# A change to a kernel

A Trainium2 kernel in raw Bass. Each change is traced through the code before it is run; then its result is given, and at the end why.

## The inputs

From the reference program:

~~~python
kernel_name = 'mk_early_fusion_d1_tok_img1024_r4_e8c935'
~~~

The reference program's inputs, by name, type and shape:

~~~text
x: float32 [32, 3, 64, 64]
txt: float32 [32, 32, 256]
L0_tok_ln1_w: float32 [768]
L0_tok_W: float32 [256, 768]
L0_tok_ln2_w: float32 [256]
L0_attn_Wq: float32 [256, 256]
L0_attn_bq: float32 [256]
L0_attn_Wk: float32 [256, 256]
L0_attn_bk: float32 [256]
L0_attn_Wv: float32 [256, 256]
L0_attn_bv: float32 [256]
L0_attn_Wo: float32 [256, 256]
L0_attn_bo: float32 [256]
L0_attn_Wks: float32 [256]
L0_attn_bks: float32 []
L0_ffn_shared_w1: float32 [256, 1024]
L0_ffn_shared_b1: float32 [1024]
L0_ffn_shared_w2: float32 [1024, 256]
L0_ffn_shared_b2: float32 [256]
L0_ffn_router_w: float32 [256, 8]
L0_ffn_router_b: float32 [8]
L0_ffn_exp_w1: float32 [8, 256, 1024]
L0_ffn_exp_b1: float32 [8, 1024]
L0_ffn_exp_w2: float32 [8, 1024, 256]
L0_ffn_exp_b2: float32 [8, 256]
~~~

## The kernel

This version passes the check below. Parts that the changes do not touch are left out, as marked.

~~~python
from contextlib import ExitStack
import numpy as np
import concourse.bass as bass
from concourse import mybir
F32 = mybir.dt.float32
BF16 = mybir.dt.bfloat16
F32R = mybir.dt.float32r
I32 = mybir.dt.int32
U32 = mybir.dt.uint32
ALU = mybir.AluOpType
ACT = mybir.ActivationFunctionType
AX = mybir.AxisListType
P = 128
# ... lines 14 to 18 left out
D = 256
KD = D // P
# ... lines 21 to 23 left out
FF = 1024
KF = FF // P
EXPERTS, TOP = 8, 2
EPS = 1e-5
TOKENS = IMAGES * SEQ
TILES = TOKENS // P
ROUNDS = 4
R_IMG = IMAGES // ROUNDS
R_TOK = R_IMG * SEQ
R_TILES = R_TOK // P
UNITS = 8
SLOT_TILES = TOP * TOKENS // P + EXPERTS - 1
ALL_TILES = TILES + SLOT_TILES
FIRST = TILES // 2
SORTED = FIRST + SLOT_TILES
ORDERS = EXPERTS + 2
RING = 2
W1_AT, W2_AT = 0, KD * FF
SPLIT = W2_AT + KF * D
# ... lines 43 to 49 stand in the diff
        self.engine, self.sem, self.n, self.base = engine, sem, 0, 0
    def ends(self, ins):
        ins.then_inc(self.sem, 1)
        self.n += 1
        return self
    def settled(self):
        self.engine.wait_ge(self.sem, self.base + self.n)
    def loop(self, i, first, per_round):
        self.base, self.n = first + i * per_round, 0
    def leave(self, first, per_round, rounds):
        assert self.n == per_round, (self.n, per_round)
        self.base, self.n = 0, first + per_round * rounds
def program(nc, a, out):
    ctx = ExitStack()
    with ctx:
        def sb(name, shape, dt=F32):
            return ctx.enter_context(nc.sbuf_tensor(name, shape, dt))
# ... lines 67 to 70 left out
        own = dram("own", [TOKENS, D])
        rows = dram("rows", [SLOT_TILES * P, D])
        ys = dram("ys", [SLOT_TILES * P, D])
        ps = ctx.enter_context(nc.psum_tensor("ps", [P, 8, 512], F32))
# ... lines 75 to 78 left out
        tri = sb("tri", [P, P], BF16)
        ones = sb("ones", [P, P], BF16)
        small = sb("small", [P, 64])
# ... lines 82 to 117 left out
        g_idf = sb("g_idf", [P, R_TILES, TOP])
        pick = sb("pick", [P, TOP, TILES, EXPERTS])
        gate = sb("gate", [P, TILES, TOP])
        cnt = sb("cnt", [P, TILES, EXPERTS], BF16)
        n_e = sb("n_e", [P, EXPERTS])
        n_cmp = sb("n_cmp", [P, EXPERTS, TILES])
        n_til = sb("n_til", [P, EXPERTS])
        one8 = sb("one8", [P, EXPERTS])
        end = sb("end", [P, EXPERTS])
        base = sb("base", [P, EXPERTS])
        where = sb("where", [P, TILES, EXPERTS])
        wsel = sb("wsel", [P, TILES, EXPERTS])
        slot_f = sb("slot_f", [P, TOP, TILES])
        slot_i = sb("slot_i", [P, TOP, TILES], I32)
        t_cmp = sb("t_cmp", [1, SLOT_TILES, EXPERTS - 1])
        order_f = sb("order_f", [1, ALL_TILES])
        at_f = sb("at_f", [1, ALL_TILES])
        need = sb("need", [1, ALL_TILES], I32)
        at = sb("at", [1, ALL_TILES], I32)
        t_alt = sb("t_alt", [1, SLOT_TILES, EXPERTS - 1])
        free_f = sb("free_f", [1, EXPERTS])
        free_i = sb("free_i", [1, 2, EXPERTS], I32)
        with ExitStack() as early:
            def sb_early(name, shape):
                return early.enter_context(nc.sbuf_tensor(name, shape, F32))
            px = sb_early("px", [P, ROUNDS, PD])
# ... lines 144 to 149 stand in the diff
                return middle.enter_context(nc.sbuf_tensor(name, shape, F32))
            qx = sb_middle("qx", [P, 2, KD, R_IMG, 2, SEQ])
            k_t = sb_middle("k_t", [P, 2, KD, R_TOK])
            v = sb_middle("v", [P, 2, R_IMG // 2, D])
        hp = sb("hp", [P, FF])
        hg = sb("hg", [P, FF])
        h_hi = sb("h_hi", [P, KF, P], F32R)
# ... lines 157 to 163 stand in the diff
        S = {n: sem(n) for n in (
            "c0_loaded", "c_loaded", "px0_loaded", "px_loaded", "tw_loaded", "tri_loaded", "w_loaded", "txt_loaded", "raw1_loaded", "raw2_loaded",
            "b1_0", "b1_1", "b2_0", "b2_1", "w_hi", "w_lo", "pad_set",
            "zeroed", "zero_set", "ones_set", "vec", "pool", "ve_tok", "rstd_tok", "ve_tail", "rstd_tail",
            "w_put", "pn_ready", "pn_tr", "pn_put", "tok_mm", "tok_taken", "tok_done",
            "ve_ready", "rstd_ready", "xn_ready", "xn_tr", "xn_put", "proj", "q_put", "k_put", "v_mm", "v_put",
            "scores", "logits", "shifted", "expd", "recip", "probs", "pr_tr", "pt_put", "av", "o_put",
            "wo_mm", "hb_ready", "h_new", "xf_ready", "xf_kept", "xf_tr", "xf_put", "rt_mm", "rt_read", "rt_lg", "rt_exp",
            "xf_stored", "rank_mm", "cnt_ready", "slots_ready", "scattered", "w1_ready", "w2_ready",
            "xs_loaded", "x_tr", "x_high", "x_put", "l1", "hp_ready", "gelu", "h_tr", "ht_hi", "ht_put", "l2", "y_ready",
# ... lines 174 to 176 left out
        SIDE_BANK = {"T": (6, 7, 6), "W": (7, 6, 7), "Q": (6, 7), "X": (6, 7, 6), "R": (7,), "K": (6, 7), "V": (6, 7)}
        def xn_puts(i, n):
            return KD * ((R_TILES + 1) * i + (n + 1 if n else 0))
        COMBINED = [j for b in range(FIRST) for j in (b, FIRST + b)]
        block = ctx.enter_context(nc.Block())
        C_LOADS = 8
        def weights_of(o):
            if o in (0, ORDERS - 1):
# ... lines 185 to 193 left out
        def _(sp):
            sp.dma_start(px[:, 0], a["patches"][0:P, :]).then_inc(S["px0_loaded"], 16)
            sp.dma_start(tw_t[:], a["tok_w"].rearrange("(k p) d -> p k d", p=P)).then_inc(S["tw_loaded"], 16)
            for i in range(1, ROUNDS):
                sp.dma_start(px[:, i], a["patches"][P * i:P * (i + 1), :]).then_inc(S["px_loaded"], 16)
            for n, name in enumerate(("wq", "wk", "wv", "wo")):
                sp.dma_start(w_t[:, n], a[name].rearrange("(k p) d -> p k d", p=P)).then_inc(S["w_loaded"], 16)
            for i in range(ROUNDS):
                sp.dma_start(h[:, R_TILES * i + 1:R_TILES * i + 3, :],
                             a["txt"].rearrange("b s d -> (b s) d")[2 * P * i:2 * P * (i + 1)]
# ... lines 204 to 214 stand in the diff
            def load(t, table, row, first=False):
                if not first:
                    sp.wait_ge(S["x_tr"], t)
                sp.dma_start(xs[:], table[bass.ds(row, 1)].rearrange("o p d -> (o p) d")).then_inc(S["xs_loaded"], 16)
# ... lines 219 to 226 stand in the diff
                load(FIRST + n, rows_t, n)
# ... lines 228 to 233 stand in the diff
            for n in range(4, FIRST):
                load(SORTED + n, own_t, FIRST + n)
            for n, j in enumerate(COMBINED):
                sp.wait_ge(S["combined"], n + 1)
                sp.dma_start(tile_rows(out, j), h[:, j, :]).then_inc(S["out_stored"], 16)
            sp.wait_ge(S["out_stored"], 16 * TILES)
        @block.gpsimd
        def _(pool):
# ... lines 242 to 244 left out
            g.memset(one8[:], 1.0).then_inc(S["ones_set"], 1)
            g.memset(pr[:], 0.0).then_inc(S["pool"], 1)
            g.memset(xn_t[:, :, :, SEQ:], 0.0).then_inc(S["ones_set"], 1)
            g.memset(order_f[:], 0.0).then_inc(S["ones_set"], 1)
            g.memset(at_f[:], 0.0).then_inc(S["ones_set"], 1)
            W_DST = ((raw[:, W1_AT:W2_AT].rearrange("p (k f) -> p k f", k=KD), S["raw1_loaded"]),
                     (raw[:, W2_AT:SPLIT].rearrange("p (k d) -> p k d", k=KF), S["raw2_loaded"]))
            def load_raw(o, layer):
                dst, loaded = W_DST[layer]
                g.dma_start(dst, weights_of(o)[layer].rearrange("(k p) c -> p k c", p=P)).then_inc(loaded, 16)
            def load_bias(o, layer):
                dst, loaded = ((b1s, b1_loaded), (b2s, b2_loaded))[layer]
                g.dma_start(dst[:, o % RING, :], weights_of(o)[2 + layer].partition_broadcast(P))\
                    .then_inc(loaded[o % RING], 16)
# ... lines 259 to 261 left out
            def high_part(dst, piece):
                g.tensor_scalar(dst(0), piece, 1.0, 0.0, ALU.mult, ALU.add).then_inc(S["w_hi"], 1)
            def low_part(dst, piece, n):
                pool.wait_ge(S["w_hi"], n + 1)
                g.tensor_tensor(dst(SPLIT), piece, dst(0).bitcast(F32), ALU.subtract).then_inc(S["w_lo"], 1)
            PIECES = SPLIT // PIECE
            def split_layer(o, layer):
                pool.wait_ge(W_DST[layer][1], 16 * (o + 1))
# ... lines 270 to 273 left out
                pool.wait_ge(S["w_lo"], PIECES * o + PIECES // 2 * (layer + 1))
            def tell_weights(o, layer):
                pool.wait_ge((b1_loaded, b2_loaded)[layer][o % RING], 16 * (o // RING + 1))
                pool.sem_inc((S["w1_ready"], S["w2_ready"])[layer], 1)
            def inverse_root(n, k, ready="ve_ready", done="rstd_ready", first=0):
                pool.wait_ge(S[ready], k)
                g.tensor_tensor(rstd[:, first:n], ve[:, first:n], half[:, first:n], ALU.pow).then_inc(S[done], 1)
# ... lines 281 to 294 left out
            def head_bias(i):
                pool.wait_ge(S["xn_ready"], R_TILES * (i + 1))
                for n in range(R_TILES):
                    h_n = h[:, R_TILES * i + n, :]
                    g.tensor_tensor(h_n, h_n, bo[:], ALU.add).then_inc(S["hb_ready"], 1)
            def multiply(n):
# ... lines 301 to 304 left out
                g.tensor_tensor(pr[:, n % 2, :, 0:SEQ], lg[:, n % 2],
                                rs[:, n % 2].unsqueeze(2).broadcast_to([2 * SEQ, 8, SEQ]), ALU.mult)\
# ... lines 307 to 313 left out
            for i in range(ROUNDS):
                before, after = i > 0, i + 1 < ROUNDS
                dst, piece = split_piece(0, i)
                for u in range(UNITS):
# ... lines 318 to 322 left out
                    if u == 3:
                        if i == 0:
                            for layer in range(2):
                                pool.wait_ge(W_DST[layer][1], 16)
                        high_part(dst, piece)
                    if u == 4:
                        low_part(dst, piece, i)
                    if before and u == 5:
                        tail_root(i - 1)
# ... lines 332 to 344 stand in the diff
            pool.wait_ge(S["xf_kept"], TILES)
            for j in range(TILES):
                for c in range(TOP):
                    g.indirect_dma_start(rows, bass.IndirectOffsetOnAxis(slot_i[:, c, j:j + 1], 0),
                                         xf[:, j, :], None).then_inc(S["scattered"], 16)
            for o in range(1, ORDERS):
                for layer in range(2):
                    if o >= RING:
                        gone = (S["hp_ready"], S["y_ready"])[layer]
                        if o == RING:
                            pool.wait_ge(gone, (2 - layer) * FIRST)
                        else:
                            e_ = o - RING - 1
                            done = pool.value_load(free_i[0:1, 1 - layer, e_:e_ + 1], min_val=FIRST,
                                                   max_val=2 * ALL_TILES)
                            pool.wait_ge(gone, done)
                            g.tensor_tensor(pad[0:1, o:o + 1], half[0:1, 0:1], half[0:1, 1:2], ALU.add)\
                                .then_inc(S["pad_set"], 1)
                        load_bias(o, layer)
                    split_layer(o, layer)
                    tell_weights(o, layer)
                    if o + 1 < ORDERS:
                        load_raw(o + 1, layer)
            pool.wait_ge(S["y_stored"], 16 * SLOT_TILES)
# ... lines 369 to 376 left out
        def _(act):
# ... lines 378 to 387 left out
            act.dma_start(rows.rearrange("(t p) d -> p t d", p=P)[:],
                          xf_s[:, 0, :].unsqueeze(1).broadcast_to([P, SLOT_TILES, D])).then_inc(S["zeroed"], 16)
            act.wait_ge(S["pool"], 2)
            s.activation(pad[0:1, 0:1], half[0:1, 0:1], ACT.Exp).then_inc(S["pad_set"], 1)
            act.wait_ge(S["ones_set"], 4)
# ... lines 393 to 419 left out
            def ffn_input(i, n):
                act.wait_ge(S["xf_tr"], R_TILES * i + n + 1)
                s.copy(xf_t[:, n].rearrange("p k c -> p (k c)"), ps[:, SIDE_BANK["X"][n], 0:KD * P])\
                    .then_inc(S["xf_put"], 1)
            def router_exp(i):
                act.wait_ge(S["rt_lg"], i + 1)
                s.activation(g_exp[:], g_lg[:], ACT.Exp).then_inc(S["rt_exp"], 1)
# ... lines 427 to 430 left out
            for i in range(ROUNDS):
                before, after = i > 0, i + 1 < ROUNDS
                for u in range(UNITS):
                    put(UNITS * i + u - 2)
                    exps(UNITS * i + u)
                    if u == 1:
                        if i > 1:
                            router_exp(i - 2)
# ... lines 439 to 442 left out
                            xn_tile(i + 1, n)
                    if after and u in (6, 7):
                        keys(i + 1, u - 6)
                    if before and u == 7:
                        for n in range(R_TILES):
                            ffn_input(i - 1, n)
# ... lines 449 to 457 stand in the diff
            def h_evac(t):
                for n in range(2):
                    act.wait_ge(S["h_tr"], 2 * t + n + 1)
                    s.copy(h_hi[:, 4 * n:4 * n + 4].rearrange("p k c -> p (k c)"), ps[:, 2 + n, :])\
                        .then_inc(S["ht_hi"], 1)
            def gelu(t):
# ... lines 464 to 480 stand in the diff
                gelu(t)
            t = ALL_TILES - 1
            h_evac(t - 1)
            gelu(t)
            h_evac(t)
        @block.vector
        def _(dve):
            e = nc.vector
            ch = Chain(dve, S["vec"])
            def variance(parts, i, sources):
                for c, src in enumerate(sources):
                    ch.ends(e.bn_stats(bn[:, parts * i + c, :], src))
            def pixels(i):
                return [px[:, i, PD // 2 * c:PD // 2 * (c + 1)] for c in range(2)]
            def settle(first, last, parts):
                ch.settled()
                for i in range(first, last):
                    ch.ends(e.bn_aggr(mv[:, i, :], bn[:, parts * i:parts * (i + 1), :]))
                ch.settled()
                e.tensor_scalar(ve[:, first:last], mv[:, first:last, 1], EPS, None, ALU.add)\
                    .then_inc(S["ve_tok"], 1)
            def scale_patches(i):
                e.tensor_scalar(pn[:, i, :], px[:, i, :], mv[:, i, 0:1], rstd[:, i:i + 1], ALU.subtract, ALU.mult)\
# ... lines 504 to 545 left out
            def spread(i, signal):
# ... lines 547 to 553 left out
                e.tensor_scalar(ve[:, 0:R_TILES], mv[:, 0:R_TILES, 1], EPS, None, ALU.add).then_inc(S[signal], 1)
            def normalise(i, dst, signal):
                for n in range(R_TILES):
                    e.tensor_scalar(dst[:, n, :], h[:, R_TILES * i + n, :], mv[:, n, 0:1], rstd[:, n:n + 1],
                                    ALU.subtract, ALU.mult).then_inc(S[signal], 1)
# ... lines 559 to 568 left out
            def shift(n):
# ... lines 570 to 578 left out
                e.tensor_tensor(lg[:, b], lg[:, b], mx[:, b].unsqueeze(2).broadcast_to([2 * SEQ, 8, SEQ]),
                                ALU.subtract).then_inc(S["shifted"], 1)
# ... lines 581 to 588 left out
            def select(i, g):
                dve.wait_ge(S["av"], UNITS * i + 4 * g + 4)
                reach(dve, S["wo_mm"], R_TILES * i)
                for k in range(KD):
                    o2 = ps[:, 4:6, :].rearrange("p c (a x) -> p (c a) x", a=2)[:, :, 2 * SEQ * k:2 * SEQ * (k + 1)]\
                        .rearrange("p b (a q) -> p b a q", a=2)
                    odd = o_odd[:, k].rearrange("p (b q) -> p b q", b=4)
                    reach(dve, S["o_put"], 8 * i + 4 * g + 2 * k - 2)
                    ch.ends(e.tensor_scalar(odd, o2[:, :, 1, :],
                                            parity[:, 1:2], vcols[:, 10 + k:11 + k], ALU.mult, ALU.add))
                    ch.settled()
                    for dst, at_q, n_q in (
                            (o_t[:, k, 0, 4 * IMG_TOK * g:4 * IMG_TOK * (g + 1)], 0, IMG_TOK),
                            (o_t[:, k, 1 + g, :], IMG_TOK, TXT_TOK)):
                        e.scalar_tensor_tensor(
                            dst.rearrange("p (b q) -> p b q", b=4), o2[:, :, 0, at_q:at_q + n_q], parity[:, 0:1],
                            odd[:, :, at_q:at_q + n_q], ALU.mult, ALU.add).then_inc(S["o_put"], 1)
            def residual(i, n):
                dve.wait_ge(S["hb_ready"], R_TILES * (i + 1))
                dve.wait_ge(S["wo_mm"], R_TILES * i + n + 1)
                h_n = h[:, R_TILES * i + n, :]
                e.tensor_tensor(h_n, ps[:, SIDE_BANK["W"][n], 0:D], h_n, ALU.add).then_inc(S["h_new"], 1)
            def tail_spread(i):
                dve.wait_ge(S["h_new"], R_TILES * (i + 1))
                spread(i, "ve_tail")
            def tail_normalise(i):
                dve.wait_ge(S["zeroed"], 16)
                dve.wait_ge(S["rstd_tail"], i + 1)
                reach(dve, S["xf_kept"], R_TILES * i)
                normalise(i, xf_s, "xf_ready")
# ... lines 619 to 622 left out
            def router_logits(i):
                dve.wait_ge(S["rt_mm"], i + 1)
                e.tensor_tensor(g_lg[:], ps[:, SIDE_BANK["R"][0], 0:R_TILES * EXPERTS]
                                .rearrange("p (n e) -> p n e", e=EXPERTS),
                                rb[:].unsqueeze(1).broadcast_to(R8), ALU.add).then_inc(S["rt_read"], 1)
                dve.wait_ge(S["rt_read"], i + 1)
                step(e.reduce_max(g_red[:], g_lg[:], AX.X))
                e.tensor_tensor(g_lg[:], g_lg[:], g_red[:].unsqueeze(2).broadcast_to(R8), ALU.subtract)\
                    .then_inc(S["rt_lg"], 1)
            def choose(i):
                dve.wait_ge(S["rt_exp"], i + 1)
                step(e.reduce_sum(g_red[:], g_exp[:], AX.X))
                step(e.reciprocal(g_rec[:], g_red[:]))
                step(e.tensor_tensor(g_prob[:], g_exp[:], g_rec[:].unsqueeze(2).broadcast_to(R8), ALU.mult))
                for n in range(R_TILES):
                    ch.ends(e.max(g_max[:, n], g_prob[:, n]))
                ch.settled()
                for n in range(R_TILES):
                    ch.ends(e.max_index(g_idx[:, n], g_max[:, n], g_prob[:, n]))
                step(e.tensor_tensor(g_red[:], g_max[:, :, 0], g_max[:, :, 1], ALU.add))
                step(e.tensor_scalar(g_red[:], g_red[:], 1e-9, None, ALU.add))
                ch.ends(e.tensor_copy(g_idf[:], g_idx[:, :, 0:TOP]))
                step(e.reciprocal(g_rec[:], g_red[:]))
                ch.ends(e.tensor_tensor(gate[:, R_TILES * i:R_TILES * (i + 1), :], g_max[:, :, 0:TOP],
                                        g_rec[:].unsqueeze(2).broadcast_to([P, R_TILES, TOP]), ALU.mult))
                for c in range(TOP):
                    e.tensor_tensor(pick[:, c, R_TILES * i:R_TILES * (i + 1), :],
                                    small[:, 43:43 + EXPERTS].unsqueeze(1).broadcast_to(R8),
                                    g_idf[:, :, c:c + 1].broadcast_to(R8), ALU.is_equal).then_inc(S["cnt_ready"], 1)
                ch.settled()
                dve.wait_ge(S["cnt_ready"], TOP * (i + 1))
# ... lines 654 to 668 left out
            e.memset(ones[:], 1.0).then_inc(S["tok_done"], 1)
            queries(0, 1)
            for i in range(ROUNDS):
                before, after = i > 0, i + 1 < ROUNDS
                for u in range(UNITS):
                    if u == 6:
                        select(i, 0)
# ... lines 676 to 679 left out
                    if i > 1 and u == 0:
                        router_logits(i - 2)
                    if after and u == 1:
                        head_normalise(i + 1)
                    if i > 1 and u == 1:
                        choose(i - 2)
                    if before and u == 2:
                        select(i - 1, 1)
                    if before and u == 4:
                        residual(i - 1, 0)
                        residual(i - 1, 1)
                    if before and u == 5:
                        residual(i - 1, 2)
                        tail_spread(i - 1)
                    if after and u in (5, 6):
                        queries(i + 1, u - 5)
# ... lines 696 to 762 stand in the diff
                e.tensor_tensor(x_lo[:].rearrange("p k c -> p (k c)"), ps[:, 5, 0:KD * P],
                                x_hi[:].rearrange("p k c -> p (k c)").bitcast(F32), ALU.subtract)\
                    .then_inc(S["x_put"], 1)
            def bias1(t, started=True):
                s_ = slot_of(t)
                for n in range(2):
                    dve.wait_ge(S["l1"], 2 * t + n + 1)
                    if started:
                        dve.wait_ge(S["gelu"], 2 * t - 1 + n)
                    e.tensor_tensor(hp[:, 512 * n:512 * (n + 1)], ps[:, n, :],
                                    b1s[:, bass.ds(s_, 1), 512 * n:512 * (n + 1)]
                                    .rearrange("p o f -> p (o f)"), ALU.add).then_inc(S["hp_ready"], 1)
            def h_evac(t):
                for n in range(2):
                    dve.wait_ge(S["ht_hi"], 2 * t + n + 1)
                    e.tensor_tensor(h_lo[:, 4 * n:4 * n + 4].rearrange("p k c -> p (k c)"), ps[:, 2 + n, :],
                                    h_hi[:, 4 * n:4 * n + 4].rearrange("p k c -> p (k c)").bitcast(F32),
                                    ALU.subtract).then_inc(S["ht_put"], 1)
            def bias2(t):
                s_ = slot_of(t)
                dve.wait_ge(S["l2"], t + 1)
                e.tensor_tensor(y[:], ps[:, 4, 0:D], b2s[:, bass.ds(s_, 1), :]
                                .rearrange("p o f -> p (o f)"), ALU.add).then_inc(S["y_ready"], 1)
            def shared_out(t, h_j):
                ch.settled()
                bias2(t)
                dve.wait_ge(S["y_ready"], t + 1)
                ch.ends(e.tensor_tensor(h_j, h_j, y[:], ALU.add))
            def sorted_out(t):
                dve.wait_ge(S["y_stored"], 16 * (t - FIRST))
                bias2(t)
            def combine(n):
                j = COMBINED[n]
                dve.wait_ge(yr_loaded[n % 2], 16 * TOP * (n // 2 + 1))
                ch.settled()
                ch.ends(e.scalar_tensor_tensor(h[:, j, :], yr[:, n % 2, 0, :], gate[:, j, 0:1], h[:, j, :],
                                               ALU.mult, ALU.add))
# ... lines 800 to 819 stand in the diff
            bias2(FIRST)
            h_evac(FIRST + 1)
            with dve.Fori(FIRST + 3, SORTED + 2) as t:
                bias1(t)
                x_evac(t + 1)
                sorted_out(t - 2)
                h_evac(t - 1)
            dve.wait_ge(S["y_stored"], 16 * SLOT_TILES)
            for t in range(SORTED + 2, ALL_TILES + 2):
                if t < ALL_TILES:
                    bias1(t)
                if t + 1 < ALL_TILES:
                    x_evac(t + 1)
                shared_out(t - 2, h[:, t - 2 - SLOT_TILES, :])
                if t - 1 < ALL_TILES:
                    h_evac(t - 1)
                if t > SORTED + 2:
                    for n in range(2):
                        combine(2 * (t - 3 - SORTED) + n)
            for n in range(2):
                combine(TILES - 2 + n)
        @block.tensor
        def _(pe):
            t_ = nc.tensor
# ... lines 844 to 893 left out
            def output(i, n):
                if n == 2:
                    pe.wait_ge(S["h_new"], R_TILES * i + 1)
                elif i + 2 < ROUNDS:
                    pe.wait_ge(S["xn_put"], xn_puts(i + 2, 2 + n))
                elif i + 1 < ROUNDS:
                    pe.wait_ge(S["v_put"], 2 * (i + 1) + 2)
                elif n == 0:
                    pe.wait_ge(S["rt_read"], i)
                else:
                    pe.wait_ge(S["xf_put"], R_TILES * i)
                pe.wait_ge(S["o_put"], 8 * (i + 1))
                for k in range(KD):
                    last = t_.matmul(ps[:, SIDE_BANK["W"][n], 0:D], o_t[:, k, n, :], w_t[:, 3, k, :],
                                     start=k == 0, stop=k == KD - 1)
                last.then_inc(S["wo_mm"], 1)
            def transpose_xf(i, n):
                if i + 2 < ROUNDS and n < 2:
                    pe.wait_ge(S["k_put"], 2 * (i + 2) + n + 1)
                elif n == 2:
                    pe.wait_ge(S["xf_put"], R_TILES * i + 1)
                pe.wait_ge(S["xf_ready"], R_TILES * i + n + 1)
                for k in range(KD):
                    last = t_.transpose(ps[:, SIDE_BANK["X"][n], P * k:P * (k + 1)], xf_s[:, n, P * k:P * (k + 1)],
                                        ident[:])
                last.then_inc(S["xf_tr"], 1)
            def route(i):
                pe.wait_ge(S["xf_put"], R_TILES * (i + 1))
                for n in range(R_TILES):
                    for k in range(KD):
                        last = t_.matmul(ps[:, SIDE_BANK["R"][0], 8 * n:8 * n + 8], xf_t[:, n, k, :], rw[:, k, :],
                                         start=k == 0, stop=k == KD - 1)
                last.then_inc(S["rt_mm"], 1)
# ... lines 927 to 980 left out
            for i in range(ROUNDS):
                before, after = i > 0, i + 1 < ROUNDS
                for u in range(UNITS):
# ... lines 984 to 1004 left out
                    if before and u == 3:
                        output(i - 1, 0)
                    if before and u == 4:
                        output(i - 1, 2)
# ... lines 1009 to 1012 left out
                if after:
                    scores(i + 1, 0)
                if before:
                    transpose_xf(i - 1, 1)
                    transpose_xf(i - 1, 2)
                    route(i - 1)
# ... lines 1019 to 1049 stand in the diff
                    w_hi, w_lo = w(k, 0), w(k, SPLIT)
                    for c, (x_part, w_part) in enumerate(((hi, w_lo), (lo, w_hi), (hi, w_hi))):
                        ins = t_.matmul(dst, x_part[:, k, :], w_part, start=(k, c) == (0, 0),
                                        stop=(k, c) == (chunks - 1, 2))
                return ins
# ... lines 1055 to 1071 stand in the diff
                        c = P * (4 * n + k)
                        last = t_.transpose(ps[:, 2 + n, P * k:P * (k + 1)], hg[:, c:c + P], ident[:])
                    last.then_inc(S["h_tr"], 1)
            def layer2(t):
                n_w = need_of(t)
# ... lines 1077 to 1093 stand in the diff
                    layer1(t, *now)
                    x_transpose(t + 1)
                    layer2(t - 2)
                    if c < 3:
                        now = need_of(t + 1), slot_of(t + 1)
                    h_transpose(t - 1)
            t = ALL_TILES - 1
            layer1(t, need_of(t), slot_of(t))
            layer2(t - 2)
            h_transpose(t - 1)
            layer2(t - 1)
            h_transpose(t)
            layer2(t)
# ... lines 1107 to 1110 left out
def constants():
# ... lines 1112 to 1114 left out
    bias = np.where(k < q, f(0), np.where(k == q, times, f(-1e30))).astype(f)
    odd = ((np.arange(P) // HS) % 2).astype(f)
    parity = np.stack([1 - odd, odd, (1 - odd) * f(HS ** -0.5), odd * f(HS ** -0.5)], 1).astype(f)
    small = np.zeros((P, 64), f)
# ... lines 1119 to 1154 left out
~~~

## The check

Each version is built for the chip and then run in the instruction-level simulator with its race detector on. The run must end, and the outputs must be finite and agree with the reference within bounds. A version can fail by a data race, a semaphore race, a deadlock, NaN or inf, wrong values, a read of memory that it has not written, or a refusal by the build. The simulator fills memory that was never written with NaN and refuses most reads of bytes that still belong to an earlier tile.

## Change 1, to the kernel above

~~~diff
--- before.py
+++ after.py
@@ -43,7 +43,7 @@
 PIECE = 1024
 KPAD = 64
 def reach(engine, sem, n):
-    if n > 0:
+    if not isinstance(n, int) or n > 0:
         engine.wait_ge(sem, n)
 class Chain:
     def __init__(self, engine, sem):
@@ -144,6 +144,7 @@
             pn = sb_early("pn", [P, ROUNDS, PD])
             pn_t = sb_early("pn_t", [P, ROUNDS, KP, P])
             tw_t = sb_early("tw_t", [P, KP, D])
+        xs = sb("xs", [P, D])
         raw = sb("raw", [P, SPLIT])
         with ExitStack() as middle:
             def sb_middle(name, shape):
@@ -157,7 +158,6 @@
         h_lo = sb("h_lo", [P, KF, P], F32R)
         x_hi = sb("x_hi", [P, KD, P], F32R)
         x_lo = sb("x_lo", [P, KD, P], F32R)
-        xs = sb("xs", [P, D])
         y = sb("y", [P, D])
         yr = sb("yr", [P, 2, TOP, D])
         sm_tri = xf_t[:, 0, 0, :]
@@ -204,11 +204,10 @@
                              .rearrange("(n p) d -> p n d", p=P)).then_inc(S["txt_loaded"], 16)
             sp.dma_start(sm_tri, a["c_tri"]).then_inc(S["tri_loaded"], 16)
             own_v = own.rearrange("(t p) d -> p t d", p=P)
-            for i in range(ROUNDS):
+            def store_round(i):
                 sp.wait_ge(S["xf_kept"], R_TILES * (i + 1))
                 sp.dma_start(own_v[:, R_TILES * i:R_TILES * (i + 1), :], xf[:, R_TILES * i:R_TILES * (i + 1), :])\
                     .then_inc(S["xf_stored"], 16)
-            sp.wait_ge(S["xf_stored"], 16 * ROUNDS)
             ys_v = ys.rearrange("(t p) d -> t p d", p=P)
             rows_t = rows.rearrange("(t p) d -> t p d", p=P)
             own_t = own.rearrange("(t p) d -> t p d", p=P)
@@ -219,8 +218,15 @@
             def store(n):
                 sp.wait_ge(S["y_ready"], FIRST + n + 1)
                 sp.dma_start(ys_v[bass.ds(n, 1)].rearrange("o p d -> (o p) d"), y[:]).then_inc(S["y_stored"], 16)
+            for i in range(ROUNDS // 2):
+                store_round(i)
+            sp.wait_ge(S["xf_stored"], 16 * (ROUNDS // 2))
             load(0, own_t, 0, first=True)
-            with sp.Fori(1, FIRST) as t:
+            store_round(ROUNDS - 2)
+            load(1, own_t, 1)
+            load(2, own_t, 2)
+            store_round(ROUNDS - 1)
+            with sp.Fori(3, FIRST) as t:
                 load(t, own_t, t)
             sp.wait_ge(S["scattered"], 16 * TOP * TILES)
             for n in range(4):
@@ -228,6 +234,7 @@
             with sp.Fori(4, SLOT_TILES) as n:
                 load(FIRST + n, rows_t, n)
                 store(n - 4)
+            sp.wait_ge(S["xf_stored"], 16 * ROUNDS)
             for n in range(4):
                 load(SORTED + n, own_t, FIRST + n)
                 store(SLOT_TILES - 4 + n)
@@ -332,13 +339,14 @@
                     if before and u == 7:
                         for n in range(R_TILES):
                             keep(i - 1, n)
+            pool.wait_ge(S["w_lo"], PIECES)
+            for layer in range(2):
+                tell_weights(0, layer)
             multiply(UNITS * ROUNDS - 1)
             tail_root(ROUNDS - 1)
             for n in range(R_TILES):
                 keep(ROUNDS - 1, n)
-            pool.wait_ge(S["w_lo"], PIECES)
             for layer in range(2):
-                tell_weights(0, layer)
                 load_raw(1, layer)
             pool.wait_ge(S["zeroed"], 16)
             pool.wait_ge(S["slots_ready"], 1)
@@ -449,9 +457,6 @@
             put(UNITS * ROUNDS - 2)
             router_exp(ROUNDS - 2)
             put(UNITS * ROUNDS - 1)
-            for n in range(R_TILES):
-                ffn_input(ROUNDS - 1, n)
-            router_exp(ROUNDS - 1)
             def x_evac(t):
                 act.wait_ge(S["x_tr"], t + 1)
                 s.copy(x_hi[:].rearrange("p k c -> p (k c)"), ps[:, 5, 0:KD * P]).then_inc(S["x_high"], 1)
@@ -464,17 +469,15 @@
                 for n in range(2):
                     act.wait_ge(S["hp_ready"], 2 * t + n + 1)
                     if n == 0:
-                        act.wait_ge(S["h_tr"], 2 * t)
-                    s.activation(hg[:, 512 * n:512 * (n + 1)], hp[:, 512 * n:512 * (n + 1)], ACT.Gelu)\
-                        .then_inc(S["gelu"], 1)
-            def gelu0():
-                for n in range(2):
-                    act.wait_ge(S["hp_ready"], n + 1)
+                        reach(act, S["h_tr"], 2 * t)
                     s.activation(hg[:, 512 * n:512 * (n + 1)], hp[:, 512 * n:512 * (n + 1)], ACT.Gelu)\
                         .then_inc(S["gelu"], 1)
             x_evac(0)
+            for n in range(R_TILES):
+                ffn_input(ROUNDS - 1, n)
             x_evac(1)
-            gelu0()
+            router_exp(ROUNDS - 1)
+            gelu(0)
             with act.Fori(1, ALL_TILES - 1) as t:
                 x_evac(t + 1)
                 h_evac(t - 1)
@@ -696,67 +699,65 @@
                     if before and u == 6:
                         tail_normalise(i - 1)
             denominators(UNITS * ROUNDS - 1)
-            last = ROUNDS - 1
-            router_logits(last - 1)
-            choose(last - 1)
-            select(last, 1)
-            for n in range(R_TILES):
-                residual(last, n)
-            tail_spread(last)
-            tail_normalise(last)
-            router_logits(last)
-            choose(last)
-            dve.wait_ge(S["cnt_ready"], TOP * ROUNDS)
-            e.tensor_tensor(cnt[:], pick[:, 0], pick[:, 1], ALU.add).then_inc(S["cnt_ready"], 1)
-            dve.wait_ge(S["rank_mm"], 1)
-            ch.ends(e.tensor_copy(n_e[:], ps[:, 7, 0:EXPERTS]))
-            ch.settled()
-            ch.ends(e.tensor_tensor(n_cmp[:], n_e[:].unsqueeze(2).broadcast_to([P, EXPERTS, TILES]),
-                                    small[:, 0:TILES].unsqueeze(1).broadcast_to([P, EXPERTS, TILES]), ALU.is_gt))
-            ch.settled()
-            ch.ends(e.reduce_sum(n_til[:], n_cmp[:], AX.X))
-            ch.settled()
-            ch.ends(e.tensor_scalar(n_til[:], n_til[:], 1.0, None, ALU.max))
-            ch.settled()
-            ch.ends(e.tensor_tensor_scan(end[:], one8[:], n_til[:], 0.0, ALU.mult, ALU.add))
-            ch.settled()
-            ch.ends(e.tensor_tensor(base[:], end[:], n_til[:], ALU.subtract))
-            ch.settled()
-            ch.ends(e.tensor_scalar(base[:], base[:], float(P), None, ALU.mult))
-            ch.settled()
-            ch.ends(e.tensor_tensor(where[:], ps[:, 6, 0:TILES * EXPERTS].rearrange("p (t e) -> p t e", e=EXPERTS),
-                                    base[:].unsqueeze(1).broadcast_to([P, TILES, EXPERTS]), ALU.add))
-            ch.settled()
-            for c in range(TOP):
-                ch.ends(e.tensor_tensor(wsel[:], where[:], pick[:, c], ALU.mult))
-                ch.settled()
-                ch.ends(e.reduce_sum(slot_f[:, c], wsel[:], AX.X))
-                ch.settled()
-            e.tensor_copy(slot_i[:], slot_f[:]).then_inc(S["slots_ready"], 1)
-            ch.ends(e.tensor_tensor(
-                t_cmp[:], small[0:1, 12:12 + SLOT_TILES].unsqueeze(2).broadcast_to([1, SLOT_TILES, EXPERTS - 1]),
-                end[0:1, 0:EXPERTS - 1].unsqueeze(1).broadcast_to([1, SLOT_TILES, EXPERTS - 1]), ALU.is_ge))
-            ch.settled()
-            dve.wait_ge(S["ones_set"], 4)
-            ch.ends(e.reduce_sum(order_f[:, FIRST:SORTED], t_cmp[:], AX.X))
-            ch.ends(e.tensor_tensor(t_alt[:], t_cmp[:], small[0:1, 51:50 + EXPERTS].unsqueeze(1)
-                                    .broadcast_to([1, SLOT_TILES, EXPERTS - 1]), ALU.mult))
-            ch.settled()
-            ch.ends(e.reduce_sum(at_f[:, FIRST:SORTED], t_alt[:], AX.X))
-            ch.settled()
-            ch.ends(e.tensor_scalar(at_f[:, FIRST:SORTED], at_f[:, FIRST:SORTED], -1.0, 1.0, ALU.mult, ALU.add))
-            ch.ends(e.tensor_scalar(order_f[:, FIRST:SORTED], order_f[:, FIRST:SORTED], 1.0, None, ALU.add))
-            ch.ends(e.tensor_scalar(order_f[:, SORTED:], order_f[:, SORTED:], float(ORDERS - 1), None, ALU.add))
-            ch.ends(e.tensor_scalar(at_f[:, SORTED:], at_f[:, SORTED:], float((ORDERS - 1) % RING), None, ALU.add))
-            ch.ends(e.tensor_scalar(free_f[:], end[0:1, :], float(FIRST), None, ALU.add))
-            ch.settled()
-            ch.ends(e.tensor_scalar(need[:], order_f[:], 1.0, None, ALU.add))
-            ch.ends(e.tensor_copy(at[:], at_f[:]))
-            ch.ends(e.tensor_scalar(free_i[:, 1, :], free_f[:], 2.0, None, ALU.mult))
-            ch.settled()
-            e.tensor_copy(free_i[:, 0, :], free_f[:]).then_inc(S["slots_ready"], 1)
-            dve.wait_ge(S["slots_ready"], 2)
+            router_logits(ROUNDS - 2)
+            choose(ROUNDS - 2)
+            select(ROUNDS - 1, 1)
+            def count():
+                dve.wait_ge(S["cnt_ready"], TOP * ROUNDS)
+                e.tensor_tensor(cnt[:], pick[:, 0], pick[:, 1], ALU.add).then_inc(S["cnt_ready"], 1)
+            def places():
+                dve.wait_ge(S["rank_mm"], 1)
+                ch.ends(e.tensor_copy(n_e[:], ps[:, 7, 0:EXPERTS]))
+                ch.settled()
+                ch.ends(e.tensor_tensor(n_cmp[:], n_e[:].unsqueeze(2).broadcast_to([P, EXPERTS, TILES]),
+                                        small[:, 0:TILES].unsqueeze(1).broadcast_to([P, EXPERTS, TILES]), ALU.is_gt))
+                ch.settled()
+                ch.ends(e.reduce_sum(n_til[:], n_cmp[:], AX.X))
+                ch.settled()
+                ch.ends(e.tensor_scalar(n_til[:], n_til[:], 1.0, None, ALU.max))
+                ch.settled()
+                ch.ends(e.tensor_tensor_scan(end[:], one8[:], n_til[:], 0.0, ALU.mult, ALU.add))
+                ch.settled()
+                ch.ends(e.tensor_tensor(base[:], end[:], n_til[:], ALU.subtract))
+                ch.settled()
+                ch.ends(e.tensor_scalar(base[:], base[:], float(P), None, ALU.mult))
+                ch.settled()
+                ch.ends(e.tensor_tensor(where[:], ps[:, 6, 0:TILES * EXPERTS].rearrange("p (t e) -> p t e", e=EXPERTS),
+                                        base[:].unsqueeze(1).broadcast_to([P, TILES, EXPERTS]), ALU.add))
+                ch.settled()
+                for c in range(TOP):
+                    ch.ends(e.tensor_tensor(wsel[:], where[:], pick[:, c], ALU.mult))
+                    ch.settled()
+                    ch.ends(e.reduce_sum(slot_f[:, c], wsel[:], AX.X))
+                    ch.settled()
+                e.tensor_copy(slot_i[:], slot_f[:]).then_inc(S["slots_ready"], 1)
+            def tables():
+                ch.ends(e.tensor_tensor(
+                    t_cmp[:], small[0:1, 12:12 + SLOT_TILES].unsqueeze(2).broadcast_to([1, SLOT_TILES, EXPERTS - 1]),
+                    end[0:1, 0:EXPERTS - 1].unsqueeze(1).broadcast_to([1, SLOT_TILES, EXPERTS - 1]), ALU.is_ge))
+                ch.settled()
+                dve.wait_ge(S["ones_set"], 4)
+                ch.ends(e.reduce_sum(order_f[:, FIRST:SORTED], t_cmp[:], AX.X))
+                ch.ends(e.tensor_tensor(t_alt[:], t_cmp[:], small[0:1, 51:50 + EXPERTS].unsqueeze(1)
+                                        .broadcast_to([1, SLOT_TILES, EXPERTS - 1]), ALU.mult))
+                ch.settled()
+                ch.ends(e.reduce_sum(at_f[:, FIRST:SORTED], t_alt[:], AX.X))
+                ch.settled()
+                ch.ends(e.tensor_scalar(at_f[:, FIRST:SORTED], at_f[:, FIRST:SORTED], -1.0, 1.0, ALU.mult, ALU.add))
+                ch.ends(e.tensor_scalar(order_f[:, FIRST:SORTED], order_f[:, FIRST:SORTED], 1.0, None, ALU.add))
+                ch.ends(e.tensor_scalar(order_f[:, SORTED:], order_f[:, SORTED:], float(ORDERS - 1), None, ALU.add))
+                ch.ends(e.tensor_scalar(at_f[:, SORTED:], at_f[:, SORTED:], float((ORDERS - 1) % RING), None, ALU.add))
+                ch.ends(e.tensor_scalar(free_f[:], end[0:1, :], float(FIRST), None, ALU.add))
+                ch.settled()
+                ch.ends(e.tensor_scalar(need[:], order_f[:], 1.0, None, ALU.add))
+                ch.ends(e.tensor_copy(at[:], at_f[:]))
+                ch.ends(e.tensor_scalar(free_i[:, 1, :], free_f[:], 2.0, None, ALU.mult))
+                ch.settled()
+                e.tensor_copy(free_i[:, 0, :], free_f[:]).then_inc(S["slots_ready"], 1)
+                dve.wait_ge(S["slots_ready"], 2)
             def slot_of(t):
+                if isinstance(t, int) and t < FIRST:
+                    return 0
                 return dve.value_load(at[0:1, bass.ds(t, 1)], min_val=0, max_val=RING - 1)
             def x_evac(t):
                 dve.wait_ge(S["x_high"], t + 1)
@@ -800,20 +801,34 @@
                 ch.settled()
                 e.scalar_tensor_tensor(h[:, j, :], yr[:, n % 2, 1, :], gate[:, j, 1:2], h[:, j, :],
                                        ALU.mult, ALU.add).then_inc(S["combined"], 1)
+            last = ROUNDS - 1
             x_evac(0)
+            for n in range(R_TILES):
+                residual(last, n)
+            tail_spread(last)
+            tail_normalise(last)
             bias1(0, started=False)
             x_evac(1)
+            router_logits(last)
+            choose(last)
+            count()
             bias1(1)
+            places()
             x_evac(2)
             h_evac(0)
+            bias1(2)
+            x_evac(3)
+            shared_out(0, h[:, 0, :])
+            h_evac(1)
+            tables()
             first = ch.n
-            with dve.Fori(2, FIRST + 2) as t:
-                ch.loop(t - 2, first, 1)
+            with dve.Fori(3, FIRST + 2) as t:
+                ch.loop(t - 3, first, 1)
                 bias1(t)
                 x_evac(t + 1)
                 shared_out(t - 2, tile_of(h, t - 2))
                 h_evac(t - 1)
-            ch.leave(first, 1, FIRST)
+            ch.leave(first, 1, FIRST - 1)
             bias1(FIRST + 2)
             x_evac(FIRST + 3)
             ch.settled()
@@ -1019,31 +1034,30 @@
             transpose_probs(UNITS * ROUNDS - 1)
             attend(UNITS * ROUNDS - 2)
             attend(UNITS * ROUNDS - 1)
-            for n in range(R_TILES):
-                output(ROUNDS - 1, n)
-            for n in range(R_TILES):
-                transpose_xf(ROUNDS - 1, n)
-            route(ROUNDS - 1)
-            pe.wait_ge(S["cnt_ready"], TOP * ROUNDS + 1)
-            pe.wait_ge(S["ones_set"], 3)
-            last = t_.matmul(ps[:, 6, 0:TILES * EXPERTS], tri[:], cnt[:].rearrange("p t e -> p (t e)"),
-                             start=True, stop=False)
-            for j in range(TILES - 1):
-                last = t_.matmul(ps[:, 6, EXPERTS * (j + 1):EXPERTS * TILES].rearrange("p (t e) -> p t e", e=EXPERTS),
-                                 ones[:], cnt[:, j:j + 1, :].broadcast_to([P, TILES - 1 - j, EXPERTS]),
-                                 start=False, stop=j == TILES - 2)
-            for j in range(TILES):
-                last = t_.matmul(ps[:, 7, 0:EXPERTS], ones[:], cnt[:, j, :], start=j == 0, stop=j == TILES - 1)
-            last.then_inc(S["rank_mm"], 1)
-            pe.wait_ge(S["slots_ready"], 2)
+            def rank():
+                pe.wait_ge(S["cnt_ready"], TOP * ROUNDS + 1)
+                pe.wait_ge(S["ones_set"], 3)
+                last = t_.matmul(ps[:, 6, 0:TILES * EXPERTS], tri[:], cnt[:].rearrange("p t e -> p (t e)"),
+                                 start=True, stop=False)
+                for j in range(TILES - 1):
+                    last = t_.matmul(ps[:, 6, EXPERTS * (j + 1):EXPERTS * TILES].rearrange("p (t e) -> p t e", e=EXPERTS),
+                                     ones[:], cnt[:, j:j + 1, :].broadcast_to([P, TILES - 1 - j, EXPERTS]),
+                                     start=False, stop=j == TILES - 2)
+                for j in range(TILES):
+                    last = t_.matmul(ps[:, 7, 0:EXPERTS], ones[:], cnt[:, j, :], start=j == 0, stop=j == TILES - 1)
+                last.then_inc(S["rank_mm"], 1)
             def x_transpose(t, first=False):
                 pe.wait_ge(S["xs_loaded"], 16 * (t + 1))
-                if not first:
+                if first:
+                    pe.wait_ge(S["o_put"], 8 * ROUNDS)
+                else:
                     pe.wait_ge(S["x_put"], t)
                 for k in range(KD):
                     last = t_.transpose(ps[:, 5, P * k:P * (k + 1)], xs[:, P * k:P * (k + 1)], ident[:])
                 last.then_inc(S["x_tr"], 1)
             def slot_of(t):
+                if isinstance(t, int) and t < FIRST:
+                    return 0
                 return pe.value_load(at[0:1, bass.ds(t, 1)], min_val=0, max_val=RING - 1)
             def in_parts(dst, hi, lo, w, chunks):
                 for k in range(chunks):
@@ -1055,17 +1069,19 @@
             def weights(s_, w_at, n):
                 return ring[:, bass.ds(s_, 1), w_at:w_at + n].rearrange("p o f -> p (o f)")
             def need_of(t):
+                if isinstance(t, int) and t < FIRST:
+                    return 1
                 return pe.value_load(need[0:1, bass.ds(t, 1)], min_val=1, max_val=ORDERS)
             def layer1(t, n_w, s_):
                 pe.wait_ge(S["w1_ready"], n_w)
                 pe.wait_ge(S["x_put"], t + 1)
-                pe.wait_ge(S["hp_ready"], 2 * t)
+                reach(pe, S["hp_ready"], 2 * t)
                 for n in range(2):
                     in_parts(ps[:, n, :], x_hi, x_lo,
                              lambda k, low: weights(s_, W1_AT + FF * k + 512 * n + low, 512), KD)\
                         .then_inc(S["l1"], 1)
             def h_transpose(t):
-                pe.wait_ge(S["ht_put"], 2 * t)
+                reach(pe, S["ht_put"], 2 * t)
                 for n in range(2):
                     pe.wait_ge(S["gelu"], 2 * t + n + 1)
                     for k in range(4):
@@ -1077,17 +1093,30 @@
                 s_ = slot_of(t)
                 pe.wait_ge(S["w2_ready"], n_w)
                 pe.wait_ge(S["ht_put"], 2 * t + 2)
-                pe.wait_ge(S["y_ready"], t)
+                reach(pe, S["y_ready"], t)
                 in_parts(ps[:, 4, 0:D], h_hi, h_lo, lambda k, low: weights(s_, W2_AT + D * k + low, D), KF)\
                     .then_inc(S["l2"], 1)
+            last = ROUNDS - 1
             x_transpose(0, first=True)
+            for n in range(R_TILES):
+                output(last, n)
             layer1(0, need_of(0), slot_of(0))
+            for n in range(R_TILES):
+                transpose_xf(last, n)
             x_transpose(1)
+            route(last)
             layer1(1, need_of(1), slot_of(1))
+            rank()
             x_transpose(2)
             h_transpose(0)
-            with pe.Fori(0, (ALL_TILES - 3) // 4) as turn:
-                first_t = 4 * turn + 2
+            for t in range(2, FIRST):
+                layer1(t, need_of(t), slot_of(t))
+                x_transpose(t + 1)
+                layer2(t - 2)
+                h_transpose(t - 1)
+            pe.wait_ge(S["slots_ready"], 2)
+            with pe.Fori(0, (ALL_TILES - 1 - FIRST) // 4) as turn:
+                first_t = 4 * turn + FIRST
                 now = need_of(first_t), slot_of(first_t)
                 for c in range(4):
                     t = first_t + c
~~~

### Trace

1. Hunks in order.
   - `reach` accepts register counts.
   - `xs` is allocated before `raw`, over the `early` buffers, instead of after `middle`.
   - SP splits the four `own` stores: rounds 0 and 1, `load(0)`, round 2, loads 1 and 2, round 3. The wait `16 * ROUNDS` moves before the second shared group.
   - Pool runs `tell_weights(0, ...)` before `multiply(last)`.
   - ACT interleaves `x_evac(0/1)`, `ffn_input`, `router_exp` and `gelu(0)`.
   - DVE turns routing into `count`, `places` and `tables`, run between tiles 0 to 2. Its loop starts at 3, and `slot_of` is static below FIRST.
   - PE defines `rank`, interleaves the last round with tiles 0 and 1, unrolls t=2..5, then waits `slots_ready` 2 and loops from FIRST.

2. Sizes. `SIDE_BANK["X"]` has three entries for `R_TILES`, so TILES=12, FIRST=6, SLOT_TILES=24+7=31, ALL_TILES=43, SORTED=37. PE's loop has (43-1-6)//4 = 9 turns, t=6..41, and the tail does 42. The unrolled part does 2..5. Every tile is covered once.

3. `xs` placement. Could the first load hit a live early buffer? `load(0)` follows `sp.wait_ge(S["xf_stored"], 16 * (ROUNDS // 2))`, whose stores wait `xf_kept` 6, which descends from round 1's residuals, long after patches became tokens. `raw` and `middle` shift by 1 KiB inside the reused area; the waits of the first `raw` load are left out. Growth is at most 1 KiB per partition, and the total cannot be formed. Nothing printed fails here.

4. SP. `own` tiles 0..5 are rounds 0 and 1: 2*3=6=FIRST, so loads 0..5 read only stored rows. Could the wait of 32 be filled by a later store? Round 2's store is issued after it. The later wait is the full 64, before tiles 6..11 are read. Loads 1, 2 and 3 wait `x_tr` 1, 2, 3, so `xs` is never overwritten early and only one load is in flight. Could store 3 block load 3 for ever? It waits `xf_kept` 12, from Pool after `tail_root(3)`; neither needs tile 3.

5. Pool. `pool.wait_ge(S["w_lo"], PIECES)` wants 4096//1024=4; `low_part` runs once per round at u==4, giving 4. `tell_weights` also waits for bias 0, a DMA whose issue is in left-out lines. `multiply(last)`, which the attention tail needs, stands behind only these waits, none on a later PE result. `load_raw(1)` still follows the `w_lo` wait, so `raw` is free.

6. Bank 5 and `x_hi`. Does `x_transpose(0)` collide with `select(last, 1)`, which reads banks 4 and 5? Each select gives 2*2=4 `o_put`, 8 per round, so 32 means that the last select finished; the `first` branch waits for 32. `x_hi` and `x_lo` lie over k_t. ACT writes `x_hi` after `x_tr` 1, issued on PE behind every attend; the Trainium skill states on its TensorE page that matmuls complete in program order, so the attention reads are over.

7. Banks 0 to 3. `layer1(0)` waits `x_put` 1, which follows `x_high` 1, which follows ACT's final `put`, and DVE's own attention reads precede its `x_evac(0)`. Banks 0 and 1 are quiet by then. `h_transpose(0)` on banks 2 and 3 is later still, and waits `gelu` 1 and 2.

8. Banks 6 and 7 in the last round. `output(3,0)` on 7 waits `rt_read` 3, `(3,1)` on 6 waits `xf_put` 9, `(3,2)` on 7 waits `h_new` 10. `transpose_xf(3,0)` waits `xf_ready` 10, after all residual reads; `(3,2)` waits `xf_put` 10. `route` waits `xf_put` 12, so bank 7's transpose is evacuated. `rank` waits `cnt_ready` 9, raised after DVE has read `route`'s result from bank 7; bank 6 was freed by `xf_put` 12. `places` waits `rank_mm`.

9. Deadlock run, start. PE: `x_transpose(0)`, outputs; the third needs residual(3,0), which DVE reaches after `x_evac(0)`, already fed. DVE then runs the tail; `rstd_tail` 4 comes from Pool. PE's `layer1(0)` needs `w1_ready` 1, now signalled earlier. `transpose_xf` needs `xf_ready`; ACT is in `ffn_input` and supplies `xf_put`. PE `x_transpose(1)`: ACT `x_evac(1)`, DVE `bias1(0)` (l1 1, 2) then `x_evac(1)`. `route` feeds `router_logits(3)`, `rt_lg` 4 feeds ACT's `router_exp(3)`, then `choose`. ACT goes on to `gelu(0)`, needing `hp_ready` 1 and 2, already given.

10. Deadlock run, continued. `layer1(1)` needs `hp_ready` 2 and `x_put` 2: present. `rank` needs `count`, which precedes `bias1(1)` on DVE: no cycle. `bias1(1)` waits `gelu` 1 and 2. ACT trip t=1: `x_evac(2)`, `h_evac(0)`, `gelu(1)`; PE gives `x_tr` 3 after `rank`, then `h_transpose(0)`. DVE: `places`, `x_evac(2)`, `h_evac(0)`, `bias1(2)` needing l1 6 and `gelu` 4. PE t=2: `layer1(2)`, `x_transpose(3)`, `layer2(0)` with `ht_put` 2, `h_transpose(1)`. DVE matches with `x_evac(3)`, `shared_out(0)`, `h_evac(1)`. ACT t=2 gives `x_high` 4, `ht_hi` 4, `gelu` 6. All advance. While DVE does `tables`, PE may run `layer1(3)` (needs `hp_ready` 6, present) and then waits on `x_put`. PE's `slots_ready` wait comes after t=5, and `tables` depends on nothing that late.

11. Tables before use. PE and DVE take slot 0 and need 1 for t<6; the table values there are `order_f` 0 plus 1 and `at_f` 0, equal. DVE's dynamic `slot_of(t)` starts at t=3, after `dve.wait_ge(S["slots_ready"], 2)`; PE at t=6 waits too. Does Pool read `free_i` before it is written? The first such load is o=3, after o=2 waited `hp_ready` 12 from `bias1(5)`, behind that same DVE wait. `slot_i` scatter keeps `slots_ready` 1.

12. Chain counts. `first = ch.n` is taken after `tables` and the unlooped `shared_out(0)`. `Fori(3, 8)` has five trips, i=0..4, one `ch.ends` each; `leave(first, 1, FIRST - 1)` uses five and asserts n==1. `ch.settled()` at trip 0 waits `first`, at trip 4 `first+4`. They agree. `shared_out` 0 to 5 are all done: t-2 runs 1..5 in the loop.

13. Single buffers. `hp`: `bias1(1)` waits `gelu` 1, then 2. `hg`: `gelu(1)` waits `h_tr` 2. `x_hi` at tile 1: `x_tr` 2 is behind `layer1(0)` on PE. `y`: `ch.settled` before `bias2` covers the previous add. `h[:, 0, :]` belongs to round 0, kept long before. The `reach` guards skip only integer counts of zero or below; registers wait, as `not isinstance(n, int)` shows.

14. Weighing. No printed line leaves an access unordered or a wait unmet. The riskiest new access is the early transpose into bank 5, closed by `pe.wait_ge(S["o_put"], 8 * ROUNDS)`; next is the relocated `xs`, closed by the `xf_stored` wait. What remains is the unseen space total and the hidden `raw` load guard. The forecast is a pass.

Verdict before the run: it passes the check (chance of passing: 83 in 100).

### Result

The version passed the check.

## Why change 1 passed

A near version failed with a data race:

~~~text
PsumBankConflict: PSUM bank conflict (core 0): DVE READ(ps) and the earlier PE WRITE(ps) both use PSUM bank 5, partitions 0-31, and nothing orders them: the earlier instruction is PE instruction #832 and engine DVE is only synchronized with PE instructions through #830.
Prior Instruction I-3799 :  PE Matmult out=[dt.float32@ps_set+2688:[[4096, 128], [1, 128]]] in=[dt.float32@ident_set:[[128, 128], [1, 128]], dt.float32@xs_set+128:[[256, 128], [1, 128]]] start_tensor_calc=True stop_tensor_calc=True is_transpose=True tile_size=(128, 128) tile_position=(0, 0)  update:S[x_tr]++1
[cut]
~~~

From that version to this one:

~~~diff
--- before.py
+++ after.py
@@ -1049,5 +1049,7 @@
             def x_transpose(t, first=False):
                 pe.wait_ge(S["xs_loaded"], 16 * (t + 1))
-                if not first:
+                if first:
+                    pe.wait_ge(S["o_put"], 8 * ROUNDS)
+                else:
                     pe.wait_ge(S["x_put"], t)
                 for k in range(KD):
~~~

The easiest place to break is PSUM bank 5. `select(last, 1)` on DVE reads `ps[:, 4:6, :]`, and after this change `x_transpose(0, first=True)` writes `ps[:, 5, ...]` directly after the last `attend`. In the kernel before the change, PE ran `output(ROUNDS - 1, n)` first, which waits `pe.wait_ge(S["o_put"], 8 * (i + 1))`, that is 32, and later `slots_ready` 2; those protected the bank.

Now `output(last, n)` comes after the transpose, so the new branch has to wait itself: `pe.wait_ge(S["o_put"], 8 * ROUNDS)`. Each `select` issues KD times two increments, 4; two per round over four rounds make 32, reached only when the last `select` has finished its bank reads.

The near version has only `if not first:`, so tile 0's transpose waits for `xs_loaded` alone. Its message names a DVE READ of `ps` and an earlier PE transpose write in bank 5 that updates `x_tr`, with DVE synchronised only through PE #830. The DVE instruction is not printed; it is likely one of `select(last, 1)`.

The rule is in the PSUM skill page: two engines in one bank and quadrant at once collide, reads included. The message applies the same by bank and partitions.

On a chip. No chip run of this version is shown, and a pass in the simulator leaves that open.

The trace in hindsight. The forecast was right. Step 6 decided it: it asked whether `x_transpose(0)` meets `select(last, 1)` in bank 5 and closed it with 32 `o_put`. The recount agrees: KD 2 times two destinations is 4 per `select`, 8 per round, 32 over four rounds.

One detail of step 10 is false and harmless: after `layer1(3)` PE does not stop on `x_put`, since `x_transpose(4)` needs only 4, already given by `x_evac(3)`; PE can run on through `layer2(1)` and `h_transpose(2)`, and during `tables` it is `layer1(4)`, needing 5, that waits. Step 2's 9 turns, step 8's counts and step 12's five trips also recount correctly.

Steps 3 and 5 left open the space total, the first `raw` load's guard and the issue of bias 0, all in left-out lines; the pass shows that the space suffices, and settles the other two for the simulator only. Step 7's "DVE's own attention reads precede" leans on the partly hidden loop.

To carry over. When a PE write to a PSUM bank is moved ahead of code that carried a wait, check that the moved write still stands behind a PE wait, its own or an earlier one, that covers the other engine's last access (read or write) to that bank, and recount that semaphore's final value.
